# Two modulated transformer blocks: quantised attention, LoRA feed-forward, attention, LoRA experts

A Trainium2 kernel in Tile, and a series of changes to it. Each change is traced through the code, then its result is given.

Four phases run in turn on eight resident `x` tiles: grouped-query attention with dequantised weights, a gated LoRA feed-forward, a second attention with 16-wide heads, and a top-2 LoRA expert layer. `mod_chunk` computes shifts, scales and gates by four matmuls per chunk over streamed `wm` tiles, and some chunks are issued between attention steps. The tensor engine writes PSUM tiles of the tags `mm`, `tr`, `sc`, `gu0` and `gu1`; the vector and scalar engines read them out into SBUF, and DMAs from the sync and GpSimd queues bring in the operands. Order comes from the framework: a reader waits for the writer, and a tile takes a slot of its tag once the earlier tile in that slot has been released by all its accessors. Each phase opens its own pools above `const`, `xpool`, `modp`, `small` and `lnp`, and a partition offers about 208 KiB in all (the Trainium skill, "SBUF — State Buffer").

## The inputs

The reference program's inputs, by name, type and shape:

~~~text
L0_attn_hidden_states: float32 [1, 1024, 512]
L0_attn_scales_q: float32 [4, 4096]
L0_attn_scales_k: float32 [4, 1024]
L0_attn_scales_v: float32 [4, 1024]
L0_attn_scales_o: float32 [32, 512]
L0_attn_qw_q: int32 [512, 4096]
L0_attn_qw_k: int32 [512, 1024]
L0_attn_qw_v: int32 [512, 1024]
L0_attn_qw_o: int32 [4096, 512]
L0_ffn_gate_w: float32 [1376, 512]
L0_ffn_up_w: float32 [1376, 512]
L0_ffn_down_w: float32 [512, 1376]
L0_ffn_gate_a: float32 [16, 512]
L0_ffn_gate_b: float32 [1376, 16]
L0_ffn_up_a: float32 [16, 512]
L0_ffn_up_b: float32 [1376, 16]
L0_ffn_down_a: float32 [16, 1376]
L0_ffn_down_b: float32 [512, 16]
L0_c: float32 [1, 512]
L0_wmod: float32 [512, 3072]
L1_attn_w_qkv: float32 [768, 512]
L1_attn_b_qkv: float32 [768]
L1_attn_w_o: float32 [512, 512]
L1_attn_b_o: float32 [512]
L1_ffn_base_W: float32 [512, 512]
L1_ffn_gate_W: float32 [28, 512]
L1_ffn_lora_A: float32 [28, 8, 512]
L1_ffn_lora_B: float32 [28, 512, 8]
L1_c: float32 [1, 512]
L1_wmod: float32 [512, 3072]
~~~

## The kernel

This version passes the check below.

~~~python
import math
from contextlib import ExitStack
import concourse.bass as bass
import concourse.tile as tile
from concourse import mybir
from concourse.masks import make_causal_mask, make_identity
from concourse._compat import with_exitstack
F32 = mybir.dt.float32
I32 = mybir.dt.int32
AF = mybir.ActivationFunctionType
ALU = mybir.AluOpType
AX = mybir.AxisListType
PSUM = bass.MemoryType.PSUM
P = 128
S = 1024
NT = S // P
D = 512
NC = D // P
EPS = 1e-5
NEG = -1e30
NH, NKV, HD = 32, 8, 128
REP = NH // NKV
ZERO = 8.0
DH, RANK = 1376, 16
NF = (DH + P - 1) // P
DHP = NF * P
HD1 = D // 32
NQKV1 = HD1 * (NH + 2 * NKV)
NE, ER, SCALING = 28, 8, 2.0
NER = NE * ER
@with_exitstack
def block_kernel(ctx: ExitStack, tc: tile.TileContext, a: dict, out: bass.AP):
    nc = tc.nc
    const = ctx.enter_context(tc.tile_pool(name="const", bufs=1))
    xpool = ctx.enter_context(tc.tile_pool(name="xpool", bufs=1))
    modp = ctx.enter_context(tc.tile_pool(name="modp", bufs=4))
    small = ctx.enter_context(tc.tile_pool(name="small", bufs=4))
    lnp = ctx.enter_context(tc.tile_pool(name="lnp", bufs=5))
    psA = ctx.enter_context(tc.tile_pool(name="psA", bufs=2, space=PSUM))
    def psum_mm():
        return psA.tile([P, 512], F32, tag="mm", name="mm")
    def psum_tr():
        return psA.tile([P, 4, P], F32, tag="tr", name="tr")
    turn = [0]
    def evict(dst, src):
        turn[0] += 1
        if turn[0] % 2:
            nc.scalar.copy(dst, src)
        else:
            nc.vector.tensor_copy(dst, src)
    ccol = []
    for l in range(2):
        t = const.tile([P, NC], F32, tag=f"ccol{l}", name=f"ccol{l}")
        nc.sync.dma_start(t, a[f"c{l}"])
        ccol.append(t)
    x = []
    for t in range(NT):
        xt = xpool.tile([P, D], F32, tag=f"x{t}", name=f"x{t}")
        nc.sync.dma_start(xt, a["x"][bass.ts(t, P), :])
        x.append(xt)
    ident = const.tile([P, P], F32, tag="ident", name="ident")
    make_identity(nc, ident)
    cmask = const.tile([P, P], F32, tag="cmask", name="cmask")
    make_causal_mask(nc, cmask, mask_val=NEG)
    eps_t = const.tile([P, 1], F32, tag="eps", name="eps_t")
    nc.vector.memset(eps_t, EPS)
    mod = {}
    def mod_prepare(l):
        sig = small.tile([P, NC], F32, tag="csig", name="csig")
        nc.scalar.activation(sig, ccol[l], AF.Sigmoid)
        sc = small.tile([P, NC], F32, tag="csilu", name="csilu")
        nc.vector.tensor_mul(sc, ccol[l], sig)
        rep = const.tile([P, NC, P], F32, tag="crep", name="crep")
        nc.vector.tensor_copy(rep, sc.unsqueeze(2).to_broadcast([P, NC, P]))
        mod[l, "rep"] = rep
    def mod_chunk(l, j):
        rep = mod[l, "rep"]
        ps = psum_mm()
        for k in range(NC):
            wm = modp.tile([P, D], F32, tag="wm", name="wm")
            nc.sync.dma_start(wm, a[f"wmod{l}"][bass.ts(k, P), bass.ts(j, D)])
            nc.tensor.matmul(ps, lhsT=rep[:, k, :], rhs=wm, start=(k == 0), stop=(k == NC - 1))
        if j in (2, 5):
            sgn = lnp.tile([P, D], F32, tag="tmp", name="sgn")
            nc.vector.tensor_scalar(sgn, ps, 0.0, 2.0, ALU.is_ge, ALU.mult)
            nc.vector.tensor_scalar(sgn, sgn, -1.0, None, ALU.add)
            mag = lnp.tile([P, D], F32, tag="tmp", name="mag")
            nc.vector.tensor_mul(mag, ps, sgn)
            g = const.tile([P, D], F32, tag=f"gate{j}", name=f"gate{j}")
            nc.vector.scalar_tensor_tensor(g, mag, 0.25, sgn, ALU.max, ALU.mult)
            mod[l, j] = g
        else:
            diag = lnp.tile([P, NC, P], F32, tag="tmp", name="diag")
            nc.vector.tensor_tensor(
                diag,
                ps.rearrange("p (c i) -> p c i", i=P),
                ident.unsqueeze(1).to_broadcast([P, NC, P]),
                ALU.mult,
            )
            col = const.tile([P, NC], F32, tag=f"mcol{l}{j}", name=f"mcol{l}{j}")
            nc.vector.tensor_reduce(col, diag, AX.X, ALU.add)
            if j in (1, 4):
                nc.vector.tensor_scalar(col, col, 1.0, None, ALU.add)
            mod[l, j] = col
    def layernorm_mod(pool, shift, scale1):
        hT = []
        for half in range(2):
            mv = small.tile([P, 4, 2], F32, tag="mv", name="mv")
            for i in range(4):
                st = small.tile([P, 6], F32, tag="bnst", name="bnst")
                nc.vector.bn_stats(st, x[4 * half + i])
                nc.vector.bn_aggr(mv[:, i, :], st)
            rstd = small.tile([P, 4], F32, tag="rstd", name="rstd")
            nc.scalar.activation(rstd, mv[:, :, 1], AF.Sqrt, bias=eps_t)
            nc.vector.reciprocal(rstd, rstd)
            xn = []
            for i in range(4):
                t = lnp.tile([P, D], F32, tag="tmp", name="xn")
                nc.vector.tensor_scalar(
                    t, x[4 * half + i], mv[:, i, 0:1], rstd[:, i : i + 1], ALU.subtract, ALU.mult
                )
                xn.append(t)
            h = pool.tile([P, NC, 512], F32, tag=f"hT{half}", name=f"hT{half}")
            for c in range(NC):
                ps = psum_tr()
                for i in range(4):
                    nc.tensor.transpose(ps[:, i, :], xn[i][:, bass.ts(c, P)], ident)
                psf = ps.rearrange("p i q -> p (i q)")
                if c % 2:
                    nc.scalar.activation(
                        h[:, c, :], psf, AF.Identity,
                        bias=shift[:, c : c + 1], scale=scale1[:, c : c + 1],
                    )
                else:
                    nc.vector.tensor_scalar(
                        h[:, c, :], psf, scale1[:, c : c + 1], shift[:, c : c + 1],
                        ALU.mult, ALU.add,
                    )
            hT.append(h)
        return hT
    def tok(hT, c, t):
        return hT[t // 4][:, c, bass.ts(t % 4, P)]
    def scores(sp, pp, qT_blk, kT, kp, qi, scale, rsum):
        nk = (qi + 1) * P
        ps = sp.tile([P, S], F32, tag="sc", name="sc")
        for n0 in range(0, nk, 512):
            w = min(512, nk - n0)
            nc.tensor.matmul(
                ps[:, n0 : n0 + w], lhsT=qT_blk, rhs=kT[kp, n0 : n0 + w], start=True, stop=True
            )
        dg = ps[:, qi * P : nk]
        nc.vector.tensor_tensor(dg, dg, cmask, ALU.add)
        nb = small.tile([P, 1], F32, tag="nb", name="nb")
        nc.vector.tensor_reduce(nb, ps[:, :nk], AX.X, ALU.max, negate=True)
        nc.vector.tensor_scalar(nb, nb, scale, None, ALU.mult)
        pr = pp.tile([P, S], F32, tag="pr", name="pr")
        nc.scalar.activation(pr[:, :nk], ps[:, :nk], AF.Exp, bias=nb, scale=scale, accum_out=rsum)
        return pr
    mod_prepare(0)
    mod_chunk(0, 0)
    mod_chunk(0, 1)
    with ExitStack() as st:
        hp = st.enter_context(tc.tile_pool(name="a0h", bufs=1))
        wp = st.enter_context(tc.tile_pool(name="a0w", bufs=3))
        kvp = st.enter_context(tc.tile_pool(name="a0kv", bufs=2))
        qp = st.enter_context(tc.tile_pool(name="a0q", bufs=8))
        rp = st.enter_context(tc.tile_pool(name="a0r", bufs=2))
        pp = st.enter_context(tc.tile_pool(name="a0p", bufs=4))
        sp = st.enter_context(tc.tile_pool(name="a0s", bufs=2, space=PSUM))
        SC0 = 1.0 / math.sqrt(HD)
        hT = layernorm_mod(hp, mod[0, 0], mod[0, 1])
        cosT = hp.tile([P, S], F32, tag="cosT", name="cosT")
        nc.sync.dma_start(cosT, a["cos0"])
        sinT = hp.tile([P, S], F32, tag="sinT", name="sinT")
        nc.sync.dma_start(sinT, a["sin0"])
        def dequant(dst, q, s):
            nc.vector.scalar_tensor_tensor(dst, q, -ZERO, s, ALU.add, ALU.mult)
        def load_qk_weight(qname, sname, h):
            wi = wp.tile([P, NC, P], I32, tag="wi", name="wi")
            nc.sync.dma_start(wi, a[qname][h])
            ws = wp.tile([P, NC, P], F32, tag="ws", name="ws")
            nc.sync.dma_start(ws, a[sname][h].partition_broadcast(P))
            wf = wp.tile([P, NC, P], F32, tag="wf", name="wf", bufs=2)
            dequant(wf, wi, ws)
            return wf
        def project_rope(dst, wf):
            for half in range(2):
                ps = psum_mm()
                for c in range(NC):
                    nc.tensor.matmul(
                        ps, lhsT=wf[:, c, :], rhs=hT[half][:, c, :],
                        start=(c == 0), stop=(c == NC - 1),
                    )
                sl = bass.ts(half, 512)
                t1 = rp.tile([P, 512], F32, tag="t1", name="t1")
                nc.vector.tensor_mul(t1, ps, cosT[:, sl])
                t2 = rp.tile([P, 512], F32, tag="t2", name="t2")
                nc.vector.tensor_mul(t2[0:64, :], ps[64:128, :], sinT[64:128, sl])
                nc.vector.tensor_mul(t2[64:128, :], ps[0:64, :], sinT[0:64, sl])
                nc.gpsimd.tensor_tensor(dst[:, sl], t1, t2, ALU.add)
        kT, vv, qT, wo = {}, {}, {}, {}
        def project_k(g):
            wf = load_qk_weight("qw_k", "s_k", g)
            kT[g] = kvp.tile([P, S], F32, tag="kT", name="kT")
            project_rope(kT[g], wf)
        def project_v(g):
            vf = wp.tile([P, NC, 2 * HD], F32, tag="vf", name="vf", bufs=1)
            for i in range(2):
                sl = slice(2 * i, 2 * i + 2)
                vi = wp.tile([P, 2, 2 * HD], I32, tag="wi", name="vi")
                nc.sync.dma_start(vi, a["qw_v"][g // 2][:, sl, :])
                vs = wp.tile([P, 2, 2 * HD], F32, tag="ws", name="vs")
                nc.sync.dma_start(vs, a["s_v"][g // 2][sl, :].partition_broadcast(P))
                dequant(vf[:, sl, :], vi, vs)
            v = kvp.tile([P, NT, 2 * HD], F32, tag="v", name="v")
            for t in range(NT):
                ps = psum_mm()
                for c in range(NC):
                    nc.tensor.matmul(
                        ps[:, : 2 * HD], lhsT=tok(hT, c, t), rhs=vf[:, c, :],
                        start=(c == 0), stop=(c == NC - 1),
                    )
                evict(v[:, t, :], ps[:, : 2 * HD])
            vv[g], vv[g + 1] = v[:, :, :HD], v[:, :, HD:]
        def project_q(h):
            wf = load_qk_weight("qw_q", "s_q", h)
            qT[h] = qp.tile([P, S], F32, tag="qT", name="qT")
            project_rope(qT[h], wf)
        def load_o_weight(g):
            w = wp.tile([P, REP, D], F32, tag="wo", name="wo", bufs=2)
            for r in range(REP):
                h = g * REP + r
                oi = wp.tile([P, D], I32, tag="wi", name="oi")
                nc.sync.dma_start(oi, a["qw_o"][h * P : (h + 1) * P, :])
                os_ = wp.tile([P, D], F32, tag="ws", name="os")
                nc.sync.dma_start(os_, a["s_o"][h].partition_broadcast(P))
                dequant(w[:, r, :], oi, os_)
            wo[g] = w
        ctxT = {}
        def head_probs(g, qi, r):
            h = g * REP + r
            rs = small.tile([P, 1], F32, tag="rs", name="rs")
            pr = scores(sp, pp, qT[h][:, bass.ts(qi, P)], kT[g], slice(0, P), qi, SC0, rs)
            nc.vector.reciprocal(rs, rs)
            nk = (qi + 1) * P
            nc.vector.tensor_scalar(pr[:, :nk], pr[:, :nk], rs, None, ALU.mult)
            return pr
        def pair_context(g, qi, pair, prs):
            pT = rp.tile([P, NT, 2, P], F32, tag="pT", name="pT")
            for j in range(2):
                for k0 in range(0, qi + 1, 4):
                    n = min(4, qi + 1 - k0)
                    ps = psum_tr()
                    for i in range(n):
                        nc.tensor.transpose(ps[:, i, :], prs[j][:, bass.ts(k0 + i, P)], ident)
                    evict(pT[:, k0 : k0 + n, j, :], ps[:, :n, :])
            ps = psum_mm()
            for kj in range(qi + 1):
                nc.tensor.matmul(
                    ps[:, : 2 * P], lhsT=vv[g][:, kj, :],
                    rhs=pT[:, kj, :, :].rearrange("p j q -> p (j q)"),
                    start=(kj == 0), stop=(kj == qi),
                )
            if pair == 0:
                ctxT[0] = rp.tile([P, REP, P], F32, tag="ctxT", name="ctxT")
            nc.scalar.copy(
                ctxT[0][:, 2 * pair : 2 * pair + 2, :].rearrange("p r q -> p (r q)"),
                ps[:, : 2 * P],
            )
            if pair == 1:
                ps = psum_mm()
                for r in range(REP):
                    nc.tensor.matmul(
                        ps, lhsT=ctxT[0][:, r, :], rhs=wo[g][:, r, :],
                        start=(r == 0), stop=(r == REP - 1),
                    )
                t = lnp.tile([P, D], F32, tag="tmp", name="ot")
                nc.vector.tensor_mul(t, ps, mod[0, 2])
                nc.gpsimd.tensor_tensor(x[qi], x[qi], t, ALU.add)
        project_k(0)
        project_v(0)
        for r in range(REP):
            project_q(r)
        load_o_weight(0)
        mod_chunk(0, 2)
        pending = None
        for g in range(NKV):
            for qi in range(NT):
                for pair in range(2):
                    prs = [head_probs(g, qi, 2 * pair + j) for j in range(2)]
                    if pending is not None:
                        pair_context(*pending)
                    pending = (g, qi, pair, prs)
                if g + 1 < NKV:
                    if qi == 1:
                        project_k(g + 1)
                        if (g + 1) % 2 == 0:
                            project_v(g + 1)
                    elif 2 <= qi < 2 + REP:
                        project_q((g + 1) * REP + qi - 2)
                    elif qi == 6:
                        load_o_weight(g + 1)
                elif qi in (3, 4, 5):
                    mod_chunk(0, qi)
        pair_context(*pending)
    with ExitStack() as st:
        hp = st.enter_context(tc.tile_pool(name="f0h", bufs=1))
        wp = st.enter_context(tc.tile_pool(name="f0w", bufs=4))
        wk = st.enter_context(tc.tile_pool(name="f0k", bufs=3))
        sp = st.enter_context(tc.tile_pool(name="f0s", bufs=2, space=PSUM))
        laT = hp.tile([P, NC, 48], F32, tag="laT", name="laT")
        nc.sync.dma_start(laT, a["gu_a"])
        lbT = hp.tile([48, DHP], F32, tag="lbT", name="lbT")
        nc.sync.dma_start(lbT, a["gu_b"])
        gus = []
        def load_gu(j):
            gu = wp.tile([P, NC, 2, P], F32, tag="gu", name="gu")
            nc.sync.dma_start(gu, a["gu_w"][j])
            gus.append(gu)
        for j in range(4):
            load_gu(j)
        daT = hp.tile([P, NF, RANK], F32, tag="daT", name="daT")
        nc.sync.dma_start(daT, a["d_a"])
        dbT = hp.tile([RANK, D], F32, tag="dbT", name="dbT")
        nc.sync.dma_start(dbT, a["d_b"])
        dw = hp.tile([P, NF, D], F32, tag="dw", name="dw")
        for j in range(NF):
            nc.gpsimd.dma_start(dw[:, j, :], a["d_w"][bass.ts(j, P), :])
        mod_prepare(1)
        mod_chunk(1, 0)
        mod_chunk(1, 1)
        hT = layernorm_mod(hp, mod[0, 3], mod[0, 4])
        la = []
        for b in range(2):
            ps = psum_mm()
            for c in range(NC):
                nc.tensor.matmul(
                    ps[:48, :], lhsT=laT[:, c, :], rhs=hT[b][:, c, :],
                    start=(c == 0), stop=(c == NC - 1),
                )
            t = hp.tile([48, 512], F32, tag=f"la{b}", name=f"la{b}")
            nc.scalar.copy(t, ps[:48, :])
            la.append(t)
        hid = []
        for j in range(NF):
            if j >= 4:
                load_gu(j)
            gu = gus[j]
            hj = hp.tile([P, S], F32, tag=f"hid{j}", name=f"hid{j}")
            hid.append(hj)
            for b in range(2):
                pgu = []
                for m in range(2):
                    ps = sp.tile([P, 512], F32, tag=f"gu{m}", name=f"pgu{m}")
                    for c in range(NC):
                        nc.tensor.matmul(
                            ps, lhsT=gu[:, c, m, :], rhs=hT[b][:, c, :], start=(c == 0), stop=False
                        )
                    lr = slice(32 * m, 32 * m + RANK)
                    nc.tensor.matmul(
                        ps, lhsT=lbT[lr, bass.ts(j, P)], rhs=la[b][lr, :], start=False, stop=True
                    )
                    pgu.append(ps)
                sg = wk.tile([P, 512], F32, tag="sg", name="sg")
                nc.scalar.activation(sg, pgu[0], AF.Sigmoid)
                nc.vector.tensor_mul(sg, pgu[0], sg)
                nc.vector.tensor_mul(hj[:, bass.ts(b, 512)], pgu[1], sg)
        for b in range(2):
            ps = psum_mm()
            for j in range(NF):
                nc.tensor.matmul(
                    ps[:RANK, :], lhsT=daT[:, j, :], rhs=hid[j][:, bass.ts(b, 512)],
                    start=(j == 0), stop=(j == NF - 1),
                )
            ld = hp.tile([RANK, 512], F32, tag=f"ld{b}", name=f"ld{b}")
            nc.scalar.copy(ld, ps[:RANK, :])
            for i in range(4):
                t = 4 * b + i
                ps = psum_mm()
                for j in range(NF):
                    nc.tensor.matmul(
                        ps, lhsT=hid[j][:, bass.ts(t, P)], rhs=dw[:, j, :], start=(j == 0), stop=False
                    )
                nc.tensor.matmul(ps, lhsT=ld[:, bass.ts(i, P)], rhs=dbT, start=False, stop=True)
                o = lnp.tile([P, D], F32, tag="tmp", name="fo")
                nc.vector.tensor_mul(o, ps, mod[0, 5])
                nc.vector.tensor_add(x[t], x[t], o)
    with ExitStack() as st:
        hp = st.enter_context(tc.tile_pool(name="a1h", bufs=1))
        prep = st.enter_context(ExitStack())
        SC1 = 1.0 / math.sqrt(HD1)
        NQK = NH + NKV
        HH = HD1 // 2
        wo1 = hp.tile([P, NC, D], F32, tag="wo1", name="wo1")
        bo = hp.tile([P, D], F32, tag="bo", name="bo")
        qT1 = hp.tile([P, NKV, S], F32, tag="qT1", name="qT1")
        kT1 = hp.tile([P, NKV, S], F32, tag="kT1", name="kT1")
        v1 = hp.tile([P, NT, P], F32, tag="v1", name="v1")
        hp = prep.enter_context(tc.tile_pool(name="a1i", bufs=1))
        wk = prep.enter_context(tc.tile_pool(name="a1j", bufs=2))
        wqkv = hp.tile([P, NC, NQKV1], F32, tag="wqkv", name="wqkv")
        for c in range(NC):
            nc.sync.dma_start(wqkv[:, c, :], a["w_qkv"][bass.ts(c, P), :])
        cs = hp.tile([P, NT, 2, HH], F32, tag="cs", name="cs")
        nc.sync.dma_start(cs, a["cs1"])
        bqkv = hp.tile([P, NQKV1], F32, tag="bqkv", name="bqkv")
        nc.sync.dma_start(bqkv, a["b_qkv"].partition_broadcast(P))
        nc.sync.dma_start(wo1, a["w_o"].rearrange("(c p) n -> p c n", p=P))
        nc.sync.dma_start(bo, a["b_o"].partition_broadcast(P))
        hT = layernorm_mod(hp, mod[1, 0], mod[1, 1])
        mod_chunk(1, 2)
        pads = []
        for i in range(2):
            qpad = hp.tile([P, NH, 32], F32, tag=f"qpad{i}", name=f"qpad{i}")
            kpad = hp.tile([P, NKV, REP, 32], F32, tag=f"kpad{i}", name=f"kpad{i}")
            nc.gpsimd.memset(qpad, 0.0)
            nc.gpsimd.memset(kpad, 0.0)
            pads.append((qpad, kpad))
        for t in range(NT):
            qkv = wk.tile([P, NQKV1], F32, tag="qkv", name="qkv")
            for n0 in range(0, NQKV1, 512):
                w = min(512, NQKV1 - n0)
                ps = psum_mm()
                for c in range(NC):
                    nc.tensor.matmul(
                        ps[:, :w], lhsT=tok(hT, c, t), rhs=wqkv[:, c, n0 : n0 + w],
                        start=(c == 0), stop=(c == NC - 1),
                    )
                nc.vector.tensor_add(qkv[:, n0 : n0 + w], ps[:, :w], bqkv[:, n0 : n0 + w])
            nc.gpsimd.tensor_copy(v1[:, t, :], qkv[:, NQK * HD1 :])
            qk = qkv[:, : NQK * HD1].rearrange("p (h i two) -> p h i two", i=HH, two=2)
            cosb = cs[:, t, 0, :].unsqueeze(1).to_broadcast([P, NQK, HH])
            sinb = cs[:, t, 1, :].unsqueeze(1).to_broadcast([P, NQK, HH])
            m = {}
            for name, part, tab, eng in (
                ("rc", 0, cosb, nc.vector),
                ("is", 1, sinb, nc.gpsimd),
                ("rs", 0, sinb, nc.gpsimd),
                ("ic", 1, cosb, nc.vector),
            ):
                m[name] = wk.tile([P, NQK, HH], F32, tag=f"m{name}", name=f"m{name}")
                eng.tensor_tensor(m[name], qk[:, :, :, part], tab, ALU.mult)
            qpad, kpad = pads[t % 2]
            for half, (u, v, op) in enumerate(
                (("rc", "is", ALU.subtract), ("rs", "ic", ALU.add))
            ):
                sl = slice(half * HH, (half + 1) * HH)
                nc.vector.tensor_tensor(qpad[:, :, sl], m[u][:, :NH, :], m[v][:, :NH, :], op)
                for r in range(REP):
                    nc.gpsimd.tensor_tensor(
                        kpad[:, :, r, sl], m[u][:, NH:, :], m[v][:, NH:, :], op
                    )
            qf = qpad.rearrange("p h e -> p (h e)")
            kf = kpad.rearrange("p g r e -> p (g r e)")
            for src, dst in ((qf, qT1), (kf, kT1)):
                for g0 in range(0, NKV, 4):
                    ps = psum_tr()
                    for i in range(4):
                        nc.tensor.transpose(ps[:, i, :], src[:, bass.ts(g0 + i, P)], ident)
                    evict(dst[:, g0 : g0 + 4, bass.ts(t, P)], ps)
        prep.close()
        wk = st.enter_context(tc.tile_pool(name="a1k", bufs=2))
        pp = st.enter_context(tc.tile_pool(name="a1p", bufs=4))
        sp = st.enter_context(tc.tile_pool(name="a1s", bufs=2, space=PSUM))
        cps = {}
        def finish_context(ps, qi, rsum):
            nc.vector.reciprocal(rsum, rsum)
            cn = lnp.tile([P, NH, HD1], F32, tag="tmp", name="cn")
            nc.vector.tensor_tensor(
                cn,
                ps.rearrange("p (h e) -> p h e", e=HD1),
                rsum.unsqueeze(2).to_broadcast([P, NH, HD1]),
                ALU.mult,
            )
            cf = cn.rearrange("p h e -> p (h e)")
            tp = psum_tr()
            for c in range(NC):
                nc.tensor.transpose(tp[:, c, :], cf[:, bass.ts(c, P)], ident)
            cT = wk.tile([P, NC, P], F32, tag="cT", name="cT")
            nc.scalar.copy(cT, tp)
            po = psum_mm()
            for c in range(NC):
                nc.tensor.matmul(
                    po, lhsT=cT[:, c, :], rhs=wo1[:, c, :], start=(c == 0), stop=(c == NC - 1)
                )
            o = lnp.tile([P, D], F32, tag="tmp", name="ao")
            nc.vector.tensor_add(o, po, bo)
            nc.vector.tensor_mul(o, o, mod[1, 2])
            nc.vector.tensor_add(x[qi], x[qi], o)
        def head_context(qi, h, pr, rsum):
            g = h // REP
            pT = wk.tile([P, NT, P], F32, tag="pT1", name="pT1", bufs=3)
            for k0 in range(0, qi + 1, 4):
                n = min(4, qi + 1 - k0)
                ps = psum_tr()
                for i in range(n):
                    nc.tensor.transpose(ps[:, i, :], pr[:, bass.ts(k0 + i, P)], ident)
                evict(pT[:, k0 : k0 + n, :], ps[:, :n, :])
            if h == 0:
                cps[0] = psum_mm()
            for kj in range(qi + 1):
                nc.tensor.matmul(
                    cps[0][:, h * HD1 : (h + 1) * HD1],
                    lhsT=pT[:, kj, :],
                    rhs=v1[:, kj, g * HD1 : (g + 1) * HD1],
                    start=(kj == 0), stop=(kj == qi),
                )
            if h == NH - 1:
                finish_context(cps[0], qi, rsum)
        pending = []
        for qi in range(NT):
            rsum = wk.tile([P, NH], F32, tag="rsum", name="rsum")
            for h in range(NH):
                g, r = h // REP, h % REP
                kp = slice(32 * r, 32 * r + HD1)
                pr = scores(
                    sp, pp, qT1[kp, g, bass.ts(qi, P)], kT1[:, g, :], kp, qi, SC1,
                    rsum[:, h : h + 1],
                )
                pending.append((qi, h, pr, rsum))
                if len(pending) > 2:
                    head_context(*pending.pop(0))
            if qi in (3, 4, 5):
                mod_chunk(1, qi)
        for p in pending:
            head_context(*p)
    with ExitStack() as st:
        hp = st.enter_context(tc.tile_pool(name="f1h", bufs=1))
        wk = st.enter_context(tc.tile_pool(name="f1k", bufs=2))
        wag = hp.tile([P, NC, NER + NE], F32, tag="wag", name="wag")
        nc.sync.dma_start(wag, a["e_ag"].rearrange("(c p) n -> p c n", p=P))
        wb = hp.tile([P, NC, D], F32, tag="wb", name="wb")
        nc.sync.dma_start(wb, a["e_base"].rearrange("(c p) n -> p c n", p=P))
        eb = []
        for i, (r0, n) in enumerate(((0, P), (P, NER - P))):
            t = hp.tile([n, D], F32, tag=f"eb{i}", name=f"eb{i}")
            nc.sync.dma_start(t, a["e_b"][r0 : r0 + n, :])
            eb.append(t)
        rank = hp.tile([P, NE], F32, tag="rank", name="rank")
        nc.gpsimd.iota(
            rank, pattern=[[-1, NE]], base=NE, channel_multiplier=0,
            allow_small_or_imprecise_dtypes=True,
        )
        hT = layernorm_mod(hp, mod[1, 3], mod[1, 4])
        ha = hp.tile([P, NT, NER + NE], F32, tag="ha", name="ha")
        for t in range(NT):
            ps = psum_mm()
            for c in range(NC):
                nc.tensor.matmul(
                    ps[:, : NER + NE], lhsT=tok(hT, c, t), rhs=wag[:, c, :],
                    start=(c == 0), stop=(c == NC - 1),
                )
            evict(ha[:, t, :], ps[:, : NER + NE])
        full = [P, NT, NE]
        lg = ha[:, :, NER:]
        rankb = rank.unsqueeze(1).to_broadcast(full)
        best, onehot = [], []
        for i in range(2):
            mx = hp.tile([P, NT], F32, tag=f"mx{i}", name=f"mx{i}")
            nc.vector.tensor_reduce(mx, lg, AX.X, ALU.max)
            oh = hp.tile(full, F32, tag=f"oh{i}", name=f"oh{i}")
            nc.vector.tensor_tensor(oh, lg, mx.unsqueeze(2).to_broadcast(full), ALU.is_equal)
            nc.vector.tensor_tensor(oh, oh, rankb, ALU.mult)
            first = hp.tile([P, NT], F32, tag=f"first{i}", name=f"first{i}")
            nc.vector.tensor_reduce(first, oh, AX.X, ALU.max)
            nc.vector.tensor_tensor(
                oh, rankb, first.unsqueeze(2).to_broadcast(full), ALU.is_equal
            )
            if i == 0:
                rest = hp.tile(full, F32, tag="rest", name="rest")
                nc.vector.scalar_tensor_tensor(rest, oh, NEG, lg, ALU.mult, ALU.add)
                lg = rest
            best.append(mx)
            onehot.append(oh)
        e2 = hp.tile([P, NT], F32, tag="e2", name="e2")
        nc.vector.tensor_sub(e2, best[1], best[0])
        nc.scalar.activation(e2, e2, AF.Exp)
        p1 = hp.tile([P, NT], F32, tag="p1", name="p1")
        nc.vector.tensor_scalar(p1, e2, 1.0, None, ALU.add)
        nc.vector.reciprocal(p1, p1)
        nc.vector.tensor_scalar(p1, p1, SCALING, None, ALU.mult)
        nc.vector.tensor_mul(e2, e2, p1)
        for oh, pw in zip(onehot, (p1, e2)):
            nc.vector.tensor_tensor(oh, oh, pw.unsqueeze(2).to_broadcast(full), ALU.mult)
        gate = onehot[0]
        nc.vector.tensor_add(gate, onehot[0], onehot[1])
        for t in range(NT):
            hg = wk.tile([P, NE, ER], F32, tag="hg", name="hg")
            nc.vector.tensor_tensor(
                hg,
                ha[:, t, :NER].rearrange("p (e r) -> p e r", r=ER),
                gate[:, t, :].unsqueeze(2).to_broadcast([P, NE, ER]),
                ALU.mult,
            )
            hf = hg.rearrange("p e r -> p (e r)")
            ps = psum_tr()
            nc.tensor.transpose(ps[:, 0, :], hf[:, :P], ident)
            nc.tensor.transpose(ps[: NER - P, 1, :], hf[:, P:], ident)
            hgT = wk.tile([P, 2, P], F32, tag="hgT", name="hgT")
            nc.scalar.copy(hgT[:, 0, :], ps[:, 0, :])
            nc.scalar.copy(hgT[: NER - P, 1, :], ps[: NER - P, 1, :])
            po = psum_mm()
            for c in range(NC):
                nc.tensor.matmul(po, lhsT=tok(hT, c, t), rhs=wb[:, c, :], start=(c == 0), stop=False)
            nc.tensor.matmul(po, lhsT=hgT[:, 0, :], rhs=eb[0], start=False, stop=False)
            nc.tensor.matmul(po, lhsT=hgT[: NER - P, 1, :], rhs=eb[1], start=False, stop=True)
            o = lnp.tile([P, D], F32, tag="tmp", name="eo")
            nc.vector.tensor_mul(o, po, mod[1, 5])
            nc.vector.tensor_add(o, o, x[t])
            nc.sync.dma_start(out[bass.ts(t, P), :], o)
def _layouts(v):
    import numpy as np
    f = np.float32
    def padded(w, rows, cols):
        o = np.zeros((rows, cols), w.dtype)
        o[: w.shape[0], : w.shape[1]] = w
        return o
    d = {"x": v["L0_attn_hidden_states"].reshape(S, D)}
    for l in range(2):
        d[f"c{l}"] = v[f"L{l}_c"].reshape(NC, P).T
        d[f"wmod{l}"] = v[f"L{l}_wmod"]
    for n, heads, w in (("q", NH, HD), ("k", NKV, HD), ("v", NKV // 2, 2 * HD)):
        q = v[f"L0_attn_qw_{n}"].reshape(NC, P, heads, w)
        d[f"qw_{n}"] = q.transpose(2, 1, 0, 3)
        d[f"s_{n}"] = v[f"L0_attn_scales_{n}"].reshape(NC, heads, w).transpose(1, 0, 2)
    d["qw_o"] = v["L0_attn_qw_o"]
    d["s_o"] = v["L0_attn_scales_o"]
    inv = f(1.0) / f(10000.0) ** (np.arange(0, HD, 2, dtype=f) / f(HD))
    ang = (np.arange(S, dtype=f)[:, None] * inv).T
    d["cos0"] = np.concatenate([np.cos(ang), np.cos(ang)])
    d["sin0"] = np.concatenate([np.sin(ang), -np.sin(ang)])
    gu = np.stack([padded(v[f"L0_ffn_{n}_w"].T, D, DHP) for n in ("gate", "up")])
    d["gu_w"] = gu.reshape(2, NC, P, NF, P).transpose(3, 2, 1, 0, 4)
    ga = np.zeros((D, 48), f)
    gb = np.zeros((48, DHP), f)
    for m, n in enumerate(("gate", "up")):
        ga[:, 32 * m : 32 * m + RANK] = v[f"L0_ffn_{n}_a"].T
        gb[32 * m : 32 * m + RANK, :DH] = v[f"L0_ffn_{n}_b"].T
    d["gu_a"] = ga.reshape(NC, P, 48).transpose(1, 0, 2)
    d["gu_b"] = gb
    d["d_w"] = padded(v["L0_ffn_down_w"].T, DHP, D)
    d["d_a"] = padded(v["L0_ffn_down_a"].T, DHP, RANK).reshape(NF, P, RANK).transpose(1, 0, 2)
    d["d_b"] = v["L0_ffn_down_b"].T
    d["w_qkv"] = v["L1_attn_w_qkv"].T
    d["b_qkv"] = v["L1_attn_b_qkv"]
    d["w_o"] = v["L1_attn_w_o"].T
    d["b_o"] = v["L1_attn_b_o"]
    inv = f(1.0) / f(10000.0) ** (np.arange(0, HD1, 2, dtype=f) / f(HD1))
    ang = np.arange(S, dtype=f)[:, None] * inv
    cs = np.stack([np.cos(ang), np.sin(ang)], axis=1)
    d["cs1"] = cs.reshape(NT, P, 2, HD1 // 2).transpose(1, 0, 2, 3)
    d["e_base"] = v["L1_ffn_base_W"].T
    d["e_ag"] = np.concatenate([v["L1_ffn_lora_A"].reshape(NER, D), v["L1_ffn_gate_W"]]).T
    d["e_b"] = v["L1_ffn_lora_B"].transpose(0, 2, 1).reshape(NER, D)
    return {n: np.ascontiguousarray(w) for n, w in d.items()}
def kernel(**inputs):
    import numpy as _np
    import concourse.bacc as _bacc
    import concourse.tile as _tile
    from concourse import mybir as _mybir
    from concourse.bass_utils import run_bass_kernel_spmd as _run
    nc = _bacc.Bacc("TRN2", target_bir_lowering=False, num_devices=1)
    arrays, args = {}, {}
    for name, w in _layouts({k: _np.asarray(w) for k, w in inputs.items()}).items():
        arrays[f"in_{name}_dram"] = w
        args[name] = nc.dram_tensor(
            f"in_{name}_dram", w.shape, _mybir.dt.from_np(w.dtype), kind="ExternalInput"
        ).ap()
    out = nc.dram_tensor("out_0_dram", (S, D), F32, kind="ExternalOutput").ap()
    with _tile.TileContext(nc) as tc:
        block_kernel(tc, args, out)
    r = _run(nc, [arrays], core_ids=[0])
    return r.results[0]["out_0_dram"].reshape(1, S, D)
~~~

## The check

Each version is built for the chip and then run in the instruction-level simulator with its race detector on. The run must end, and the outputs must be finite and agree with the reference within bounds. A version can fail by a data race (a PSUM bank conflict among them), a semaphore race, a deadlock, NaN or inf, wrong values, a read of memory that it has not written, or a refusal by the build. The simulator fills memory that was never written with NaN and refuses most reads of bytes that still belong to an earlier tile. Tile gives a tile its slot at its first write; tiles of one tag take their slots in the order in which the code first writes them, while other ready work may be reordered; a deadlock over slots is found when the kernel is built.

## Change 1, to the kernel above

~~~diff
--- before.py
+++ after.py
@@ -33,7 +33,7 @@
     nc = tc.nc
     const = ctx.enter_context(tc.tile_pool(name="const", bufs=1))
     xpool = ctx.enter_context(tc.tile_pool(name="xpool", bufs=1))
-    modp = ctx.enter_context(tc.tile_pool(name="modp", bufs=4))
+    modp = ctx.enter_context(tc.tile_pool(name="modp", bufs=2))
     small = ctx.enter_context(tc.tile_pool(name="small", bufs=4))
     lnp = ctx.enter_context(tc.tile_pool(name="lnp", bufs=5))
     psA = ctx.enter_context(tc.tile_pool(name="psA", bufs=2, space=PSUM))
~~~

The change lowers `bufs` of the pool `modp` from 4 to 2, so the `wm` tiles of `mod_chunk` rotate through two slots instead of four. Two things are to be checked: whether each `wm` tile has its last reader before the code's write of the tile two places later needs its slot, and whether every matmul of a chunk's accumulation into `ps` reads the weight rows loaded for its own `k`.

Each trip over `k` makes a new `wm`, fills it with one `nc.sync.dma_start` and reads it in one `nc.tensor.matmul`, so the only reader stands directly after the writer. With two slots, the load of the tile two places later waits for that one matmul. The matmul of trip `k` needs `rep`, the slot of `ps` and its own `wm`, and none of these depends on a later `wm`. At a chunk border, the loads for `k` = 0 and 1 wait for the previous chunk's matmuls for `k` = 2 and 3, and `ps` waits only for `mm` tiles that earlier code reads out. No circle forms over the 12 chunks and 48 loads.

The load names rows `bass.ts(k, P)`, and the same trip pairs `rhs=wm` with `lhsT=rep[:, k, :]`. The matmul waits for that DMA, and the DMA that refills the slot waits for the matmul, so the rows of `k + 2` cannot land under the read for `k`. The flags `start=(k == 0)` and `stop=(k == NC - 1)` are untouched, and `modp` shrinks from 8 to 4 KiB.

Verdict: it passes the check.

Result: the version passed the check.

## Change 2, to the kernel above

~~~diff
--- before.py
+++ after.py
@@ -75,11 +75,15 @@
         mod[l, "rep"] = rep
     def mod_chunk(l, j):
         rep = mod[l, "rep"]
+        wm = modp.tile([P, NC, D], F32, tag="wm", name="wm")
+        nc.sync.dma_start(
+            wm, a[f"wmod{l}"][:, j * D : (j + 1) * D].rearrange("(k p) n -> p k n", p=P)
+        )
         ps = psum_mm()
         for k in range(NC):
-            wm = modp.tile([P, D], F32, tag="wm", name="wm")
-            nc.sync.dma_start(wm, a[f"wmod{l}"][bass.ts(k, P), bass.ts(j, D)])
-            nc.tensor.matmul(ps, lhsT=rep[:, k, :], rhs=wm, start=(k == 0), stop=(k == NC - 1))
+            nc.tensor.matmul(
+                ps, lhsT=rep[:, k, :], rhs=wm[:, k, :], start=(k == 0), stop=(k == NC - 1)
+            )
         if j in (2, 5):
             sgn = lnp.tile([P, D], F32, tag="tmp", name="sgn")
             nc.vector.tensor_scalar(sgn, ps, 0.0, 2.0, ALU.is_ge, ALU.mult)
~~~

The change replaces the four `wm` loads of `mod_chunk` by one DMA into a `[P, NC, D]` tile, whose slices the four matmuls read. Two things are to be checked: whether the rearranged source places row `k * P + p` of `wmod` at `wm[p, k, :]`, and whether `modp`, with four slots of the new tile size, fits in SBUF beside the pools open in each phase.

The source slice has 512 rows, and `"(k p) n -> p k n"` with `p=P` reads row number `k * 128 + p` as partition `p`, second index `k`. So `wm[:, k, :]` holds the 128 rows of block `k`, and it meets `rep[:, k, :]` in the matmul. On the SBUF side the partition is dim 0. The placement is right.

The new tile takes `NC * D * 4` bytes, 8 KiB per partition, and `bufs=4` makes `modp` 32 KiB where it was 8. `modp` stays open for the whole kernel. With `const` 7.3, `xpool` 16, `small` 0.9 and `lnp` 10, the first attention starts at 66.2 KiB.

There `a0h` adds 24 (two `hT` of 8, `cosT` and `sinT` of 4), `a0w` 36, `a0kv` 24 and `a0q` 32, which gives 182.2 KiB. About 25.8 of the 208 KiB remain. `a0r` has the tags `t1` 2, `t2` 2, `pT` 8 and `ctxT` 2, with two slots each: 28 KiB. It does not fit, and `a0p` with 16 KiB would still follow, so the build refuses `a0r`.

Verdict: the build refuses it.

Result: the version was refused by the build.

~~~text
ValueError: Not enough space for pool "a0r" with 28 kb per partition, max_allocated=0 in MemoryType.SB. There was 25.625 kb per partition left
  Pool allocated at kernel.py:171
  line 675, in kernel: block_kernel(tc, args, out)
~~~

## Change 3, to the kernel above

~~~diff
--- before.py
+++ after.py
@@ -83,11 +83,10 @@
         if j in (2, 5):
             sgn = lnp.tile([P, D], F32, tag="tmp", name="sgn")
             nc.vector.tensor_scalar(sgn, ps, 0.0, 2.0, ALU.is_ge, ALU.mult)
-            nc.vector.tensor_scalar(sgn, sgn, -1.0, None, ALU.add)
             mag = lnp.tile([P, D], F32, tag="tmp", name="mag")
-            nc.vector.tensor_mul(mag, ps, sgn)
+            nc.vector.tensor_scalar(mag, ps, 0.25, None, ALU.abs_max)
             g = const.tile([P, D], F32, tag=f"gate{j}", name=f"gate{j}")
-            nc.vector.scalar_tensor_tensor(g, mag, 0.25, sgn, ALU.max, ALU.mult)
+            nc.vector.scalar_tensor_tensor(g, sgn, -1.0, mag, ALU.add, ALU.mult)
             mod[l, j] = g
         else:
             diag = lnp.tile([P, NC, P], F32, tag="tmp", name="diag")
@@ -387,17 +386,12 @@
                 nc.vector.tensor_add(x[t], x[t], o)
     with ExitStack() as st:
         hp = st.enter_context(tc.tile_pool(name="a1h", bufs=1))
-        prep = st.enter_context(ExitStack())
+        wk = st.enter_context(tc.tile_pool(name="a1k", bufs=2))
+        pp = st.enter_context(tc.tile_pool(name="a1p", bufs=4))
+        sp = st.enter_context(tc.tile_pool(name="a1s", bufs=2, space=PSUM))
         SC1 = 1.0 / math.sqrt(HD1)
         NQK = NH + NKV
         HH = HD1 // 2
-        wo1 = hp.tile([P, NC, D], F32, tag="wo1", name="wo1")
-        bo = hp.tile([P, D], F32, tag="bo", name="bo")
-        qT1 = hp.tile([P, NKV, S], F32, tag="qT1", name="qT1")
-        kT1 = hp.tile([P, NKV, S], F32, tag="kT1", name="kT1")
-        v1 = hp.tile([P, NT, P], F32, tag="v1", name="v1")
-        hp = prep.enter_context(tc.tile_pool(name="a1i", bufs=1))
-        wk = prep.enter_context(tc.tile_pool(name="a1j", bufs=2))
         wqkv = hp.tile([P, NC, NQKV1], F32, tag="wqkv", name="wqkv")
         for c in range(NC):
             nc.sync.dma_start(wqkv[:, c, :], a["w_qkv"][bass.ts(c, P), :])
@@ -405,7 +399,9 @@
         nc.sync.dma_start(cs, a["cs1"])
         bqkv = hp.tile([P, NQKV1], F32, tag="bqkv", name="bqkv")
         nc.sync.dma_start(bqkv, a["b_qkv"].partition_broadcast(P))
+        wo1 = hp.tile([P, NC, D], F32, tag="wo1", name="wo1")
         nc.sync.dma_start(wo1, a["w_o"].rearrange("(c p) n -> p c n", p=P))
+        bo = hp.tile([P, D], F32, tag="bo", name="bo")
         nc.sync.dma_start(bo, a["b_o"].partition_broadcast(P))
         hT = layernorm_mod(hp, mod[1, 0], mod[1, 1])
         mod_chunk(1, 2)
@@ -416,6 +412,9 @@
             nc.gpsimd.memset(qpad, 0.0)
             nc.gpsimd.memset(kpad, 0.0)
             pads.append((qpad, kpad))
+        qT1 = hp.tile([P, NKV, S], F32, tag="qT1", name="qT1")
+        kT1 = hp.tile([P, NKV, S], F32, tag="kT1", name="kT1")
+        v1 = hp.tile([P, NT, P], F32, tag="v1", name="v1")
         for t in range(NT):
             qkv = wk.tile([P, NQKV1], F32, tag="qkv", name="qkv")
             for n0 in range(0, NQKV1, 512):
@@ -458,10 +457,6 @@
                     for i in range(4):
                         nc.tensor.transpose(ps[:, i, :], src[:, bass.ts(g0 + i, P)], ident)
                     evict(dst[:, g0 : g0 + 4, bass.ts(t, P)], ps)
-        prep.close()
-        wk = st.enter_context(tc.tile_pool(name="a1k", bufs=2))
-        pp = st.enter_context(tc.tile_pool(name="a1p", bufs=4))
-        sp = st.enter_context(tc.tile_pool(name="a1s", bufs=2, space=PSUM))
         cps = {}
         def finish_context(ps, qi, rsum):
             nc.vector.reciprocal(rsum, rsum)
~~~

The change computes the gate with `ALU.abs_max` and a fused add and multiply, and merges the `prep` pools of the second attention into `a1h` and `a1k`, opened with `a1p` and `a1s` at the start. Two things are to be checked: whether `g` keeps its sign and its 0.25 floor on magnitude for every `ps`, and whether all pools now open together fit in SBUF and PSUM.

`sgn` is 2 where `ps` is at least 0 and 0 elsewhere, so the fused `ALU.add` of -1.0 gives +1 or -1. `ALU.abs_max` with 0.25 is meant to make `mag` the larger of the two magnitudes. Their product would then carry the sign of `ps` and a magnitude of at least 0.25, which is what the old four operations gave.

In PSUM, `psA` uses four banks (`mm` and `tr`, one bank each, two slots). `a1s` uses four more, as a `sc` tile is 4 KiB and has two slots. Eight of eight banks are used.

In SBUF, `const`, `xpool`, `modp`, `small` and `lnp` hold 42.2 KiB. `a1h` now carries `wo1` 8, `bo` 2, `qT1` 32, `kT1` 32, `v1` 4, `wqkv` 12, `cs` 0.5, `bqkv` 3, `hT` 16 and four pads 16: 125.5 KiB. `a1k` carries two slots of `qkv` 3, the four `m` tables 5, `cT` 2 and `rsum` 0.125, plus three `pT1` of 4: 32.25 KiB. The sum is 200.0, which leaves about 8 of the 208 KiB. `a1p` needs four `pr` of 4, 16 KiB, and the build refuses it.

Verdict: the build refuses it.

Result: the version was refused by the build.

~~~text
ValueError: Not enough space for pool "a1p" with 16 kb per partition, max_allocated=0 in MemoryType.SB. There was 7.875 kb per partition left
  Pool allocated at kernel.py:390
  line 666, in kernel: block_kernel(tc, args, out)
~~~

## Change 4, to the kernel above

~~~diff
--- before.py
+++ after.py
@@ -180,7 +180,7 @@
             nc.sync.dma_start(wi, a[qname][h])
             ws = wp.tile([P, NC, P], F32, tag="ws", name="ws")
             nc.sync.dma_start(ws, a[sname][h].partition_broadcast(P))
-            wf = wp.tile([P, NC, P], F32, tag="wf", name="wf", bufs=2)
+            wf = wp.tile([P, NC, P], F32, tag="wf", name="wf")
             dequant(wf, wi, ws)
             return wf
         def project_rope(dst, wf):
~~~

The change drops `bufs=2` from the `wf` tile in `load_qk_weight`, so that the tag takes the three slots of its pool `a0w`. Two things are to be checked: whether the pools open during the first attention fit in a partition of SBUF with the third `wf` slot, and whether each `wf` keeps its slot until the matmuls of both halves in `project_rope` have read it.

A `wf` tile is `NC * P * 4` bytes, 2 KiB, so `a0w` grows to `wi` 6, `ws` 6, `wf` 6, `vf` 4 and `wo` 16: 38 KiB. Beside it stand `a0h` 24, `a0kv` 24, `a0q` 32, `a0r` 28 and `a0p` 16, above the 42.2 KiB of `const`, `xpool`, `modp`, `small` and `lnp`. The total is 204.2 KiB, under the 208 KiB of a partition, so every pool of the phase is placed. PSUM is not touched.

`project_k` and `project_q` each call `load_qk_weight` once and pass the tile straight to `project_rope`, where two halves times `NC` = 4 matmuls read it. All eight stand in the code before the next `wf` is made. The slot of one `wf` goes to the tile three places later, whose `dequant` waits for those eight reads. The matmuls need `hT`, which is complete, and `mm` slots, whose earlier tiles are all read out by earlier code. None of these depends on a later `wf`, so the slot always comes free and no half reads another head's weights.

Verdict: it passes the check.

Result: the version passed the check.

## Change 5, to the kernel above

~~~diff
--- before.py
+++ after.py
@@ -416,6 +416,9 @@
             nc.gpsimd.memset(qpad, 0.0)
             nc.gpsimd.memset(kpad, 0.0)
             pads.append((qpad, kpad))
+        qT1 = hp.tile([P, NKV, S], F32, tag="qT1", name="qT1")
+        kT1 = hp.tile([P, NKV, S], F32, tag="kT1", name="kT1")
+        v1 = hp.tile([P, NT, P], F32, tag="v1", name="v1")
         for t in range(NT):
             qkv = wk.tile([P, NQKV1], F32, tag="qkv", name="qkv")
             for n0 in range(0, NQKV1, 512):
~~~

The change calls `hp.tile` again for `qT1`, `kT1` and `v1` after the pads are built, where `hp` names the pool `a1i`. Two things are to be checked: whether `a1i` with these three tiles fits in SBUF beside `a1h` and the other open pools, and whether the bytes of `qT1`, `kT1` and `v1` still belong to them when `scores` and `head_context` read them.

The tiles repeated in `a1i` are `qT1` and `kT1`, `NKV * S * 4` bytes or 32 KiB each, and `v1`, 4 KiB: 68 KiB together. The older calls on `a1h` remain. A pool is sized by the tags its `tile` calls name, whether or not a tile is ever written, so `a1h` still takes `wo1` 8, `bo` 2, `qT1` 32, `kT1` 32 and `v1` 4, which is 78 KiB. `a1i` needs `wqkv` 12, `cs` 0.5, `bqkv` 3, `hT` 16, the four pads 16 and now 68 more: 115.5 KiB.

`const`, `xpool`, `modp`, `small` and `lnp` hold 42.2 KiB, and `a1h` brings that to 120.2. About 87.8 of the 208 KiB remain, less than `a1i` asks for. The build refuses `a1i`.

The second place holds a fault too: `scores` and `head_context` read these tiles after `prep.close()`, when `a1k` and `a1p` take over the bytes of `a1i`, while a release must wait for those reads. That conflict belongs to the scheduling of slots, and the pool has to be placed before that, so the space is met first.

Verdict: the build refuses it.

Result: the version was refused by the build.

~~~text
ValueError: Not enough space for pool "a1i" with 115.5 kb per partition, max_allocated=0 in MemoryType.SB. There was 87.625 kb per partition left
  Pool allocated at kernel.py:399
  line 674, in kernel: block_kernel(tc, args, out)
~~~

## Change 6, to the kernel above

~~~diff
--- before.py
+++ after.py
@@ -487,15 +487,17 @@
             nc.vector.tensor_add(o, po, bo)
             nc.vector.tensor_mul(o, o, mod[1, 2])
             nc.vector.tensor_add(x[qi], x[qi], o)
-        def head_context(qi, h, pr, rsum):
-            g = h // REP
-            pT = wk.tile([P, NT, P], F32, tag="pT1", name="pT1", bufs=3)
+        def head_transpose(qi, h, pr, rsum):
+            pT = wk.tile([P, NT, P], F32, tag="pT1", name="pT1", bufs=4)
             for k0 in range(0, qi + 1, 4):
                 n = min(4, qi + 1 - k0)
                 ps = psum_tr()
                 for i in range(n):
                     nc.tensor.transpose(ps[:, i, :], pr[:, bass.ts(k0 + i, P)], ident)
                 evict(pT[:, k0 : k0 + n, :], ps[:, :n, :])
+            return qi, h, pT, rsum
+        def head_context(qi, h, pT, rsum):
+            g = h // REP
             if h == 0:
                 cps[0] = psum_mm()
             for kj in range(qi + 1):
@@ -507,7 +509,12 @@
                 )
             if h == NH - 1:
                 finish_context(cps[0], qi, rsum)
-        pending = []
+        probs, turned = [], []
+        def advance(ready, done):
+            if len(turned) > done:
+                head_context(*turned.pop(0))
+            if len(probs) > ready:
+                turned.append(head_transpose(*probs.pop(0)))
         for qi in range(NT):
             rsum = wk.tile([P, NH], F32, tag="rsum", name="rsum")
             for h in range(NH):
@@ -517,13 +524,12 @@
                     sp, pp, qT1[kp, g, bass.ts(qi, P)], kT1[:, g, :], kp, qi, SC1,
                     rsum[:, h : h + 1],
                 )
-                pending.append((qi, h, pr, rsum))
-                if len(pending) > 2:
-                    head_context(*pending.pop(0))
+                probs.append((qi, h, pr, rsum))
+                advance(2, 0)
             if qi in (3, 4, 5):
                 mod_chunk(1, qi)
-        for p in pending:
-            head_context(*p)
+        while probs or turned:
+            advance(0, 0)
     with ExitStack() as st:
         hp = st.enter_context(tc.tile_pool(name="f1h", bufs=1))
         wk = st.enter_context(tc.tile_pool(name="f1k", bufs=2))
~~~

The change splits the transposes out of `head_context` into `head_transpose`, queues heads in `probs` and `turned` through `advance`, and gives `pT1` four slots. Two things are to be checked: whether the `pr`, `pT1` and `rsum` tiles awaiting use never outnumber the slots of their tags, and whether `head_context` takes every head once and in order, so that `cps[0]` is complete when `finish_context` reads it.

At head `i` of the 256, the code writes `pr` of `i`, runs `head_context` of `i - 3`, then `head_transpose` of `i - 2`. `probs` thus holds at most three tiles after an append, against four `pr` slots, and `pr` of `i` takes the slot of `i - 4`, transposed two steps earlier. `turned` is popped before it grows, so one `pT1` waits, against four slots. `rsum` of one `qi` is last read at `h` = 2 of the next, or in the drain for the last `qi`; at most two are alive, against two slots. `a1k` grows to 20.25 KiB, and 42.2 + 78 + 20.25 + 16 = 156.5 KiB fits.

Both lists are appended at the end and popped at 0, so heads keep their order. The loop ends with one head in `turned` and two in `probs`, and three calls of `advance(0, 0)` drain them. `finish_context` comes with `h == NH - 1`, before the next `qi` rebinds `cps[0]`. Within the bank each head's group ends before the next starts, and a starting matmul clears bits, not data (the Trainium skill, "PSUM — Partial Sum Buffer"), so earlier columns survive.

Verdict: it passes the check.

Result: the version passed the check.
